# A change to a kernel

A Trainium2 kernel in raw Bass. Each change is traced through the code before it is run; then its result is given, and at the end why.

## The inputs

The reference program's inputs, by name, type and shape:

~~~text
x: float32 [32, 128, 1024]
ctx_4096: float32 [32, 128, 1024]
L0_xattn_Wq: float32 [128, 128]
L0_xattn_bq: float32 [128]
L0_xattn_Wk: float32 [128, 128]
L0_xattn_bk: float32 [128]
L0_xattn_Wv: float32 [128, 128]
L0_xattn_bv: float32 [128]
L0_xattn_Wo: float32 [128, 128]
L0_xattn_bo: float32 [128]
L0_xattn_gn_w: float32 [128]
L0_xattn_gn_b: float32 [128]
L1_xattn_Wq: float32 [1024, 1024]
L1_xattn_Aq: float32 [1024, 16]
L1_xattn_Bq: float32 [16, 1024]
L1_xattn_Wk: float32 [1024, 256]
L1_xattn_Ak: float32 [1024, 16]
L1_xattn_Bk: float32 [16, 256]
L1_xattn_Wv: float32 [1024, 256]
L1_xattn_Av: float32 [1024, 16]
L1_xattn_Bv: float32 [16, 256]
L1_xattn_Wo: float32 [1024, 1024]
L1_xattn_Ao: float32 [1024, 16]
L1_xattn_Bo: float32 [16, 1024]
~~~

## The kernel

This version passes the check below. Parts that the changes do not touch are left out, as marked.

~~~python
from contextlib import ExitStack
import concourse.bass as bass
from concourse import mybir
F32 = mybir.dt.float32
F32R = mybir.dt.float32r
BF16 = mybir.dt.bfloat16
ALU = mybir.AluOpType
ACT = mybir.ActivationFunctionType
AX_X = mybir.AxisListType.X
P = 128
BANK = 512
DMA = 16
def xattn_two_layers(nc, x, ctx_4096, ctx_turned, first_layer, wkv_in, w_units, factors_kv, factors_q, factors_o, out):
    B, E, L = x.shape
# ... lines 15 to 23 left out
    NQ = NKV // GQ
# ... lines 25 to 27 left out
    GB = 4
# ... lines 29 to 32 left out
    SCORE0 = float(E) ** -0.5
# ... lines 34 to 37 left out
    with ExitStack() as ctx:
# ... lines 39 to 41 left out
        def sb(name, shape, dt=F32):
            size = 4
            for n in shape[1:]:
                size *= n
            a = at[0]
            at[0] = a + (size + 31) // 32 * 32
            assert at[0] <= end, (name, at[0], end)
            return nc.alloc_sbuf_tensor_at(name, shape, dt, offset=a)
# ... lines 50 to 66 left out
        x_in[0] = sb("x_in0", [P, L])
        y_in[1] = sb("y_in1", [P, L])
        x_in[1] = sb("x_in1", [P, L])
        yT[1] = sb("yT1", [P, NC, 2, P], F32R)
        x_hi = sb("x_hi", [P, L], F32R)
        x_lo = sb("x_lo", [P, L], F32R)
        h_out = [sb(f"h_out{i}", [P, L]) for i in range(2)]
# ... lines 74 to 78 left out
        COLS = {"kv": 2 * KV, "q": HID, "o": HID}
        lora, lora_raw = {}, {}
        def factor_tiles(table, name, dt, *which):
# ... lines 82 to 102 stand in the diff
        bn = sb("bn", [P, 2, 6])
        st, st2, both_st, mv, dev, ve, rstd = (
            norm[:, 0:1], norm[:, 1:2], norm[:, 0:2], norm[:, 2:4], norm[:, 4:5], norm[:, 5:6], norm[:, 6:7])
        xbias, nm, gsc, gbi = ([norm[:, 8 + 2 * k + i:9 + 2 * k + i] for i in range(2)] for k in range(4))
# ... lines 107 to 114 left out
        SCORE_ROWS, STACK_ROWS, LSE_ROWS = slice(0, 3 * HD), slice(0, 3 * HD + 2), slice(3 * HD, 3 * HD + 2)
        BOTH_ROWS, THIRD_ROWS = slice(0, 2 * HD), slice(2 * HD, 3 * HD)
# ... lines 117 to 166 left out
        def f32(ap):
            return ap.bitcast(F32)
        wqT0, wkT0, woT0 = (w0T[:, i * P:(i + 1) * P] for i in range(3))
# ... lines 170 to 181 stand in the diff
            *(f"score_in{i}" for i in range(4)),
            "score_keys0", "score_keys1", *(f"again_in{i}" for i in range(4)), "rows_in0", "rows_in1", "v_in0", "v_in1", "sc_mm", "max", "neg", "exp",
# ... lines 184 to 187 left out
        CONST = {n: i + 1 for i, n in enumerate((
            "ident_zero", "mask_zero", "ident", "above", "mask", "half", "avg", "stats"))}
# ... lines 190 to 194 left out
        def unit_of(b):
            return FIRST_Q + b - 1
# ... lines 197 to 200 left out
        LATE_STATS = B - 3
# ... lines 202 to 215 left out
        def raw_out(n):
            return DMA * len(range(FIRST_O + (n - FIRST_O) % RAW, n + 1, RAW))
# ... lines 218 to 229 stand in the diff
        for n in range(NC):
            small["prep", n] = bank((4, 5, 0, 1)[n % 4])
            if n >= 4:
                small_freed["prep", n] = ("prep_merged", n - 3)
        for b in range(B - 1):
            small["kT", b] = bank(3)[:, 2 * P:4 * P]
            if b:
                small_freed["kT", b] = ("kT", b)
# ... lines 238 to 242 left out
        PRODUCT_SLOTS = {i: (m, part) for m, both in enumerate(((0, 1), (2, 3), (4, 5), (7, 8), (9, 10), (11, 12), (13, 15)))
                         for part, i in enumerate(both)}
# ... lines 245 to 248 left out
        LOG_GROUPS = ((0, 1, 2, 3), (4, 5), (6,), (7,))
# ... lines 250 to 368 left out
        def log_columns(chunk):
            first = LOG_GROUPS[chunk][0] % GB * GB * NQ
            return slice(first, first + GB * NQ * len(LOG_GROUPS[chunk]))
# ... lines 372 to 376 left out
            return bank(turn_bank(i)).rearrange("p (c n) -> p c n", c=GROUP)
        def op_part(m, part):
# ... lines 379 to 384 stand in the diff
                    name, count = small_freed[key]
                    pe.wait_ge(S[name], count)
                return small[key]
            def wait_yT(b, half):
                pe.wait_ge(S["yT_lo"], 2 * b + half + 1)
            def prep_product(n):
                m, c, half = units[n]
                ps = small_bank("prep", n)
# ... lines 393 to 397 left out
                pe.matmul(ps, lora[m][FACTOR_ROWS, c * P:(c + 1) * P],
                          lora[m][FACTOR_ROWS, HID + half * BANK:HID + (half + 1) * BANK],
                          start=True, stop=True).then_inc(S["prep_mm"], 1)
            def gram_products(b):
                if b:
                    pe.wait_ge(S["gram_m"], b)
                    pe.wait_ge(S["gram_h"], b)
# ... lines 405 to 409 left out
                m.then_inc(S["gram_mm"], 1)
            def kv_products(b, chunks):
                final = NC - 1
                for c in chunks:
                    if c == 0 and b:
                        pe.wait_ge(S["kv"], b)
                    if b == 0:
                        wait_yT(0, c // 4)
                        pe.wait_ge(S["wkv_lo_dve" if c in LOWER else "wkv_lo_pool"],
                                   (LOWER if c in LOWER else POOL_LOWER).index(c) + 1)
                    for part, w in ((0, wkv_hi), (0, wkv_lo), (1, wkv_hi)):
                        first = c == 0 and part == 0 and w is wkv_hi
                        m = pe.matmul(bank(2), yT[b % 2][:, c, part, :], w[:, c, :], start=first,
                                      stop=c == final and part == 1)
                    if c == final:
                        m.then_inc(S["kv_mm"], 1)
            def turn_gram(b):
                ps = small_bank("gram", b)
# ... lines 428 to 442 stand in the diff
                pe.wait_ge(S["gram"], b + 1)
                pe.matmul(ps[:, 0:P], gram[:], wkT0, start=True, stop=True).then_inc(S["t1_mm"], 1)
# ... lines 445 to 453 stand in the diff
                pe.matmul(ps[:, 0:P], att[:], woT0, start=True, stop=True).then_inc(S["n1_mm"], 1)
            def mix_product(b):
                ps = small_bank("mix", b)
                pe.wait_ge(S["n1"], b + 1)
                pe.matmul(ps[:, 0:P], wv0[:], n1[:], start=True, stop=True)
                pe.matmul(ps[:, P:P + 1], n1[:], bv_col, start=True, stop=True).then_inc(S["mix_mm"], 1)
            def turn_k(b):
                ps = small_bank("kT", b)
                pe.wait_ge(S["kv_keys"], b + 1)
                for c in range(KV // P):
                    m = pe.transpose(ps[:, c * P:(c + 1) * P], kv_sb[b % 2][:, c * P:(c + 1) * P], ident[:])
                m.then_inc(S["kT_mm"], 1)
            def mixed_x(b):
                if b == 0:
                    pe.wait_ge(S["prep_merged"], NC)
# ... lines 469 to 472 left out
                pe.wait_ge(S["mix_hi"], b + 1)
                for part, xs in ((0, x_hi), (0, x_lo), (1, x_hi)):
                    if part:
                        pe.wait_ge(S["mix_lo"], b + 1)
                    elif xs is x_hi:
                        pe.wait_ge(S["x_hi"], b + 1)
                    else:
                        pe.wait_ge(S["x_lo"], b + 1)
# ... lines 481 to 484 left out
                m.then_inc(S["mx_mm"], 1)
            def turn_h(i):
# ... lines 487 to 489 left out
                elif turn_bank(i) == 3:
                    pe.wait_ge(S["gram_m"], B)
                    pe.wait_ge(S["gram_h"], B)
                    pe.wait_ge(S["kT"], B - 1)
# ... lines 494 to 560 left out
            def scores(n):
                k, g = divmod(n, GQ)
                place = score_place[n]
                if n == 0:
                    pe.wait_ge(S["h"], B)
                    pe.wait_ge(S["kT"], B)
                    pe.wait_ge(S["ve"], B)
# ... lines 568 to 577 left out
            def turn_log(chunk):
# ... lines 579 to 587 left out
                for i in range(len(LOG_GROUPS[chunk])):
                    first = columns.start + i * GB * NQ
# ... lines 590 to 620 left out
            pe.wait_ge(S["const"], CONST["ident"])
# ... lines 622 to 628 left out
            prep_product(6)
            t1_product(0)
            kv_products(0, (0,))
# ... lines 632 to 637 stand in the diff
            kv_products(0, (7,))
            mix_product(0)
            for b in range(1, B):
                last = b == B - 1
                gram_products(b)
                kv_products(b, (0,))
                turn_gram(b)
                kv_products(b, (1,))
                t1_product(b)
# ... lines 647 to 652 stand in the diff
                    turn_h(0)
                kv_products(b, (4,))
                n1_product(b)
                kv_products(b, (5,))
# ... lines 657 to 670 stand in the diff
            turn_k(B - 1)
            for w in range(END):
# ... lines 673 to 678 left out
                elif w < QUERY_SLOTS:
# ... lines 680 to 699 left out
        def scalar_program(act):
# ... lines 701 to 708 left out
            def round_yT(b, half=None):
                if b >= B:
                    return
                if b >= 2:
                    act.wait_ge(S["kv_mm"], b - 1)
                    act.wait_ge(S["gram_mm"], b - 1)
                act.wait_ge(S[f"yT_in{b % 2}"], DMA * (b // 2 + 1))
                of = yT_chunks(half)
                act.copy(yT[b % 2][:, of, 0, :], yT_in[b % 2][:, of, :]).then_inc(S["yT_hi"], 1)
            def prep_round(n):
# ... lines 719 to 724 left out
                act.wait_ge(S["prep_merged"], n + 1)
# ... lines 726 to 735 left out
            def begin_gram(b):
                if b:
                    act.wait_ge(S["gram_turn"], b)
                    act.wait_ge(S["gram_h"], b)
                act.wait_ge(S["gram_mm"], b + 1)
                act.copy(gram_mixed[:], bank(3)[:, P:2 * P]).then_inc(S["gram_m"], 1)
            def split_x(b):
                act.wait_ge(S[f"x_in{b % 2}"], DMA * (b // 2 + 1))
                if b:
                    act.wait_ge(S["mx_mm"], b)
                act.copy(x_hi[:], x_in[b % 2][:]).then_inc(S["x_hi"], 1)
            def sum_y(b):
                if b >= B:
                    return
                if b >= 2:
                    act.wait_ge(S["t1"], b - 1)
# ... lines 752 to 764 stand in the diff
            def softmax0(b):
                act.wait_ge(S["s_neg"], b + 1)
                act.activation(att[:], att[:], ACT.Exp, bias=att_stat[:, 1:2], scale=1.0,
# ... lines 768 to 774 stand in the diff
                if b >= 2:
                    act.wait_ge(S[f"h_out{b % 2}"], DMA * (b // 2))
                act.wait_ge(S["gbi"], b + 1)
                act.activation(h_out[b % 2][:], mixed_banks(b)[:], ACT.Identity, bias=gbi[b % 2],
                               scale=gsc[b % 2]).then_inc(S["h"], 1)
# ... lines 780 to 786 left out
            def evacuate_kT(b):
# ... lines 788 to 790 left out
                act.copy(kT_sb[b % 2][:, :, 0, :], small["kT", b][:, 0:KV].rearrange("p (q t) -> p q t", q=NQ)).then_inc(S["kT_hi"], 1)
# ... lines 792 to 811 left out
            def probabilities(n):
# ... lines 813 to 819 left out
                act.activation(probT[:, n % PROBS, :], again_bank(n), ACT.Exp, scale=SCORE1).then_inc(S["st_exp"], 1)
# ... lines 821 to 833 left out
            prep_round(0)
            begin_gram(0)
# ... lines 836 to 842 stand in the diff
            softmax0(0)
            round_yT(1, 0)
# ... lines 845 to 849 left out
            for b in range(1, B):
                last = b == B - 1
# ... lines 852 to 859 stand in the diff
                    write_h(b - 3)
                evacuate_kT(b - 1)
# ... lines 862 to 867 stand in the diff
                evacuate_n1(b)
                split_x(b)
                if b > 1 and unit_of(b - 1) < FIRST_O:
                    prep_round(unit_of(b - 1))
# ... lines 872 to 897 left out
        def vector_program(dve):
            def lower_part(m, rows, of):
                return dve.tensor_tensor(lora[m][rows, of], lora_raw[m][rows, of], f32(lora[m][rows, of]), ALU.subtract)
            def lower_a(m):
                dve.wait_ge(S["lora_a_hi"], 3)
                lower_part(m, A_LOWER, slice(0, HID)).then_inc(S["lora_a_lo"], 1)
            def lower_b(m):
                dve.wait_ge(S["lora_b_hi"], MODULES[m])
                lower_part(m, B_LOWER, slice(HID, HID + COLS[m])).then_inc(S["lora_b_lo"], 1)
            def rest_yT(b, half):
                if b >= B:
                    return
                dve.wait_ge(S["yT_hi"], 2 * b + half + 1 if b < 2 else b + 3)
                of = yT_chunks(half)
                dve.tensor_tensor(yT[b % 2][:, of, 1, :], yT_in[b % 2][:, of, :], f32(yT[b % 2][:, of, 0, :]),
                                  ALU.subtract).then_inc(S["yT_lo"], 1)
            def prep_merge(n):
                raw = raw_piece(n)
                if n < FIRST_Q:
                    if n % 2 == 0:
                        dve.wait_ge(S[f"wkv_in{n // 2}"], DMA)
                else:
                    dve.wait_ge(S[f"w_raw{raw_of(n)}"], raw_in(n))
                dve.wait_ge(S["prep_mm"], n + 1)
                dve.scalar_tensor_tensor(raw, small["prep", n], LORA_SCALE, raw, ALU.mult, ALU.add).then_inc(S["prep_merged"], 1)
            def begin_gram(b):
                if b:
                    dve.wait_ge(S["t1_mm"], b)
                dve.wait_ge(S["gram_m"], b + 1)
                dve.tensor_tensor(gram[:], bank(3)[:, 0:P], gram_mixed[:], ALU.add).then_inc(S["gram_h"], 1)
            def finish_gram(b):
                dve.wait_ge(S["gram_h"], b + 1)
                dve.wait_ge(S["gram_turn"], b + 1)
                dve.tensor_tensor(gram[:], small["gram", b][:, 0:P], gram[:], ALU.add).then_inc(S["gram"], 1)
# ... lines 932 to 938 stand in the diff
                dve.wait_ge(S["mx_mm"], b + 1)
                for half in range(2):
                    dve.bn_stats(bn[:, half, :], mixed_banks(b)[:, half * BANK:(half + 1) * BANK]).then_inc(S["bn"], 1)
                dve.wait_ge(S["bn"], 2 * (b + 1))
# ... lines 943 to 959 stand in the diff
                dve.tensor_scalar(ve, var, EPS, None, ALU.add).then_inc(S["ve"], 1)
            def norm_scale(b):
                if b >= 2:
                    dve.wait_ge(S["h"], b - 1)
                dve.wait_ge(S["pow"], b + 1)
                dve.tensor_scalar(gsc[b % 2], rstd, gnw_col, None, ALU.mult).then_inc(S["gsc"], 1)
# ... lines 966 to 978 stand in the diff
                dve.wait_ge(S["s_max"], b + 1)
                dve.tensor_scalar(att_stat[:, 1:2], att_stat[:, 0:1], -1.0, None, ALU.mult).then_inc(S["s_neg"], 1)
            def softmax0_end(b):
# ... lines 982 to 984 left out
                dve.tensor_scalar(att[:], att[:], att_stat[:, 3:4], None, ALU.mult).then_inc(S["att"], 1)
            def add_mix(b):
                ps = small["mix", b]
                dve.wait_ge(S["mix_mm"], b + 1)
                dve.tensor_tensor(mix[:], ps[:, 0:P], ident[:], ALU.add).then_inc(S["mix"], 1)
                dve.tensor_tensor(xbias[b % 2], ps[:, P:P + 1], bo_col, ALU.add).then_inc(S["xbias"], 1)
            def rest_mix(b):
                dve.wait_ge(S["mix_hi"], b + 1)
                dve.tensor_tensor(mix_split[:, 1, :], mix[:], f32(mix_split[:, 0, :]), ALU.subtract).then_inc(S["mix_lo"], 1)
            def split_hT(i):
                hi, lo = hT_tile(i)
                if i >= 8:
# ... lines 997 to 1002 left out
                    dve.tensor_scalar(hi, turned(i), 1.0, None, ALU.mult).then_inc(S["hT_hi"], 1)
                dve.wait_ge(S["hT_hi"], i + 1)
                dve.tensor_tensor(lo, turned(i), f32(hi), ALU.subtract).then_inc(S["hT_lo"], 1)
            def rest_kT(b):
                dve.wait_ge(S["kT_hi"], b + 1)
                dve.tensor_tensor(kT_sb[b % 2][:, :, 1, :], small["kT", b][:, 0:KV].rearrange("p (q t) -> p q t", q=NQ),
                                  f32(kT_sb[b % 2][:, :, 0, :]), ALU.subtract).then_inc(S["kT"], 1)
            def split_q(u):
# ... lines 1011 to 1013 left out
                if u == 0:
                    dve.wait_ge(S["mx_mm"], B)
# ... lines 1016 to 1021 left out
                dve.tensor_scalar(hi, made, 1.0, None, ALU.mult).then_inc(S["q_hi"], 1)
                dve.wait_ge(S["q_hi"], u + 1)
                dve.tensor_tensor(lo, made, f32(hi), ALU.subtract).then_inc(S["q_lo"], 1)
            def maxima(n):
# ... lines 1026 to 1037 left out
                dve.tensor_scalar(negs[:, n % RING, :], largest, -SCORE1, None, ALU.mult).then_inc(S["neg"], 1)
            def log_sums(chunk):
# ... lines 1040 to 1042 left out
                dve.scalar_tensor_tensor(top, part, 1.0 / SCORE1, top, ALU.mult, ALU.add).then_inc(S["lse"], 1)
# ... lines 1044 to 1056 left out
            def out_lo(m, half):
# ... lines 1058 to 1061 left out
                dve.tensor_tensor(wo[m][1][:, of, :], wo_raw[m][:, of, :], f32(wo[m][0][:, of, :]),
                                  ALU.subtract).then_inc(S["wo_lo"], 1)
            def split_op(pair, m):
# ... lines 1065 to 1078 left out
                dve.tensor_scalar(op_part(m, 0), tile, 1.0, None, ALU.mult).then_inc(S["op_hi"], 1)
                dve.wait_ge(S["op_hi"], PRODUCTS * pair + m + 1)
                dve.tensor_tensor(op_part(m, 1), tile, f32(op_part(m, 0)), ALU.subtract).then_inc(S["op_lo"], 1)
            def combine(pair, which):
                a11, a12, a21, a22 = (c_sb[:, i, :] for i in range(4))
                if which == 1:
                    dve.wait_ge(S["c"], 4 * pair + 4)
                    dve.wait_ge(S["op_lo"], PRODUCTS * pair + 1)
                    dve.tensor_tensor(a11, a11, a21, ALU.subtract).then_inc(S["comb"], 1)
                elif which == 2:
# ... lines 1089 to 1091 left out
                    dve.tensor_tensor(s2_sb[:], a22, a11, ALU.subtract).then_inc(S["comb"], 1)
                elif which == 3:
                    dve.wait_ge(S["comb"], 4 * pair + 2)
                    dve.tensor_tensor(a21, a21, a22, ALU.add).then_inc(S["comb"], 1)
                else:
                    dve.wait_ge(S["op_lo"], PRODUCTS * pair + 2)
                    dve.wait_ge(S["comb"], 4 * pair + 3)
                    dve.tensor_tensor(a12, a12, s2_sb[:], ALU.subtract).then_inc(S["comb"], 1)
            def add_out(pair, which):
# ... lines 1101 to 1108 left out
                if (pair, which) == LAST_PRODUCT:
                    for half, columns in enumerate(halves):
# ... lines 1111 to 1113 left out
                        dve.tensor_tensor(h_blk[block][:, columns], out_bank(pair, which - half)[:, columns],
                                          h_blk[block][:, columns], ALU.add).then_inc(S["o"], 1)
                else:
                    dve.wait_ge(S["o_mm"], products + which + 1)
                    dve.tensor_tensor(h_blk[block][:], made, h_blk[block][:], ALU.add).then_inc(S["o"], 1)
                    if (pair, which) == (PAIRS - 1, 4):
                        dve.wait_ge(S["h_blk3"], DMA * PAIRS)
                        dve.tensor_tensor(h_blk[3][:, halves[1]], made[:, halves[1]], h_blk[3][:, halves[1]],
                                          ALU.add).then_inc(S["o"], 1)
            def prep_lower(n):
                raw, hi, lo = prep_parts(n)
                dve.wait_ge(S["prep_hi"], n + 1)
                dve.tensor_tensor(lo, raw, f32(hi), ALU.subtract).then_inc(S["wkv_lo_dve"], 1)
            lower_b("kv")
            dve.wait_ge(S["lora_a_hi"], 1)
            lower_part("kv", A_LOWER, slice(0, BANK)).then_inc(S["lora_a_dve"], 1)
            rest_yT(0, 0)
            rest_yT(0, 1)
            prep_merge(0)
# ... lines 1133 to 1141 stand in the diff
            prep_merge(3)
            finish_gram(0)
            prep_merge(4)
            evacuate_t1(0)
            prep_merge(5)
# ... lines 1147 to 1152 stand in the diff
            prep_lower(7)
            rest_yT(1, 0)
            rest_yT(1, 1)
            add_mix(0)
            lower_a("q")
            for b in range(1, B):
                last = b == B - 1
                begin_gram(b)
                finish_gram(b)
                evacuate_t1(b)
                if b == 1:
# ... lines 1164 to 1169 stand in the diff
                if b == 1:
                    lower_b("q")
                partition_stats(b - 1)
                rest_yT(b + 1, 0)
                if last:
# ... lines 1175 to 1191 stand in the diff
                    split_hT(3)
            rest_kT(B - 1)
            partition_stats(B - 1)
            for w in range(END + 1):
# ... lines 1196 to 1199 left out
                if w == 2:
                    deviation(B - 1)
                if w == 3:
                    norm_factors(B - 1)
                if w == 4:
                    norm_scale(B - 1)
                if w == 5:
                    prep_merge(N_UNITS - 1)
# ... lines 1208 to 1246 left out
        def gpsimd_program(pool):
            pool.memset(ident[:], 0.0).then_inc(S["const"], 1)
            pool.memset(score_bias[:], 0.0).then_inc(S["const"], 1)
            pool.wait_ge(S["const"], CONST["ident_zero"])
            pool.affine_select(out=ident[:], in_=ident[:], compare_op=ALU.not_equal, fill=1.0, base=0,
                               pattern=[[-1, P]], channel_multiplier=1).then_inc(S["const"], 1)
            mask = score_bias[:].rearrange("p (b e) -> p b e", b=H0)
            pool.wait_ge(S["const"], CONST["mask_zero"])
            pool.affine_select(out=mask, in_=mask, compare_op=ALU.is_ge, fill=OFF_BLOCK, base=0,
                               pattern=[[-D0, H0], [0, D0]], channel_multiplier=1).then_inc(S["const"], 1)
            pool.wait_ge(S["const"], CONST["above"])
# ... lines 1258 to 1264 stand in the diff
                pool.wait_ge(S["prep_hi"], n + 1)
                pool.tensor_tensor(lo, raw, f32(hi), ALU.subtract).then_inc(S["wkv_lo_pool" if n < FIRST_Q else "prep_lo"], 1)
            def out_sum(made, a, b):
                for c in range(GROUP):
                    done = pool.tensor_tensor(made[:, c, :], a[:, c, :], b[:, c, :], ALU.subtract)
# ... lines 1270 to 1286 left out
            def power(b):
                pool.wait_ge(S["ve"], b + 1)
                pool.tensor_tensor(rstd, ve, minus_half[:], ALU.pow).then_inc(S["pow"], 1)
            def lower_a(m, first=0):
                of = slice(first, HID)
                pool.wait_ge(S["lora_a_hi"], {"kv": 2, "o": 4}[m])
                pool.tensor_tensor(lora[m][A_LOWER, of], lora_raw[m][A_LOWER, of], f32(lora[m][A_LOWER, of]),
                                   ALU.subtract).then_inc(S["lora_a_lo"], 1)
                pool.wait_ge(S["lora_a_lo"], MODULES[m])
            def lower_b(m):
                of = slice(HID, HID + COLS[m])
                pool.wait_ge(S["lora_b_hi"], MODULES[m])
                pool.tensor_tensor(lora[m][B_LOWER, of], lora_raw[m][B_LOWER, of], f32(lora[m][B_LOWER, of]),
                                   ALU.subtract).then_inc(S["lora_b_lo"], 1)
                pool.wait_ge(S["lora_b_lo"], MODULES[m])
# ... lines 1302 to 1315 stand in the diff
                if b == 2:
                    pool.wait_ge(S["x_lo"], b + 1)
                    lower_a("o")
                if b == 5:
                    pool.wait_ge(S["x_lo"], b + 1)
                    lower_b("o")
                if b > 1 and unit_of(b - 1) < FIRST_O:
                    prep_rest(unit_of(b - 1))
                if b - 1 >= LATE_STATS:
# ... lines 1325 to 1331 left out
        def sync_program(sp):
            def load_factor(m):
                sp.dma_start(lora_raw[m][FACTOR_ROWS, :], FACTORS[m]).then_inc(S[f"lora_in_{m}"], DMA)
            def load_yT(b):
                if b >= B:
                    return
                if b >= 2:
                    sp.wait_ge(S["yT_lo"], 2 * (b - 1))
                sp.dma_start(yT_in[b % 2][:], ctx_turned[b]).then_inc(S[f"yT_in{b % 2}"], DMA)
            def load_y(b):
                if b >= B:
                    return
                if b >= 2:
                    sp.wait_ge(S["ysum"], b - 1)
                sp.dma_start(y_in[b % 2][:], ctx_4096[b]).then_inc(S[f"y_in{b % 2}"], DMA)
            def load_x(b):
                if b >= B:
                    return
                if b >= 2:
                    sp.wait_ge(S["x_hi"], b - 1)
                    sp.wait_ge(S["x_lo"], b - 1)
# ... lines 1353 to 1362 left out
            def finish_unit(n):
                m, c, half = units[n]
                if m == "o":
                    sp.wait_ge(S["prep_merged"], n + 1)
# ... lines 1367 to 1374 left out
            def write_kv(b):
                sp.wait_ge(S["kv"], b + 1)
                sp.wait_ge(S["kT"], b + 1)
# ... lines 1378 to 1596 left out
def stacked(parts):
    import numpy as np
    (a0, b0) = parts[0]
    rank, cols = a0.shape[1], sum(b.shape[1] for _, b in parts)
    block = np.zeros((32, a0.shape[0] + cols), a0.dtype)
# ... lines 1602 to 1606 left out
    return np.concatenate([block] * 3)
def laid_out(inputs):
    import numpy as np
    w = {n[3:].replace("xattn_", ""): np.asarray(a) for n, a in inputs.items() if n.startswith("L1")}
    w0 = {n[3:].replace("xattn_", ""): np.asarray(a) for n, a in inputs.items() if n.startswith("L0")}
# ... lines 1612 to 1618 stand in the diff
        return rows.reshape(2, 4, 4, 32, -1).transpose(0, 2, 1, 3, 4).reshape(size, -1)
    halves_q = w["Wq"].reshape(size // P, P, 2, BANK).transpose(0, 2, 1, 3)
# ... lines 1621 to 1623 left out
    return {"x": inputs["x"], "ctx_4096": y, "ctx_turned": y.reshape(len(y), P, -1, P).transpose(0, 3, 2, 1),
            "first_layer": first, "wkv": wkv, "w_units": np.stack(units),
            "factors_kv": stacked([(w["Ak"], w["Bk"]), (w["Av"], w["Bv"])]), "factors_q": stacked([(w["Aq"], w["Bq"])]),
            "factors_o": stacked([(heads_last(w["Ao"]), w["Bo"])])}
def kernel(**inputs):
    import numpy as np
# ... lines 1630 to 1642 left out
~~~

## The check

Each version is built for the chip and then run in the instruction-level simulator with its race detector on. The run must end, and the outputs must be finite and agree with the reference within bounds. A version can fail by a data race, a semaphore race, a deadlock, NaN or inf, wrong values, a read of memory that it has not written, or a refusal by the build. The simulator fills memory that was never written with NaN and refuses most reads of bytes that still belong to an earlier tile.

## Change 1, to the kernel above

~~~diff
--- before.py
+++ after.py
@@ -82,21 +82,23 @@
             for m in which:
                 table[m] = sb(f"{name}_{m}", [P, HID + COLS[m]], dt)
         factor_tiles(lora, "lora", F32R, "kv", "o")
-        ones_avg = sb("ones_avg", [P, P])
-        first = sb("first", [P, 6 * P + 5])
-        w0T, wv0, bqk = first[:, 0:3 * P], first[:, 3 * P:4 * P], first[:, 4 * P:6 * P].rearrange("p (a n) -> p a n", a=2)
+        ones_avg = sb("ones_avg", [P, P], F32R)
+        first = sb("first", [P, 5 * P + 5])
+        w0T, wv0, bk_row = first[:, 0:3 * P], first[:, 3 * P:4 * P], first[:, 4 * P:5 * P]
         score_bias = sb("score_bias", [P, P])
-        bq_col, bv_col, bo_col, gnw_col, gnb_col = (first[:, 6 * P + i:6 * P + i + 1] for i in range(5))
-        bq_scaled = sb("bq_scaled", [P, 1])
+        bq_col, bv_col, bo_col, gnw_col, gnb_col = (first[:, 5 * P + i:5 * P + i + 1] for i in range(5))
+        bq_scaled = sb("bq_scaled", [P, 2])
         minus_half = sb("minus_half", [P, 1])
         y_sum = sb("y_sum", [P, 2])
         gram_mixed = sb("gram_mixed", [P, P])
         gram = sb("gram", [P, P])
         t1 = sb("t1", [P, P])
-        s_bq = sb("s_bq", [P, P])
+        y_keys = sb("y_keys", [P, P])
+        averaged = sb("averaged", [P, 2, 2 + P], F32R)
+        stat_sums = sb("stat_sums", [P, 2])
         att = sb("att", [P, P])
         n1 = sb("n1", [P, P])
-        mix = sb("mix", [P, P])
+        mix = n1
         mix_split = sb("mix_split", [P, 2, P], F32R)
         att_stat = sb("att_stat", [P, 4])
         norm = sb("norm", [P, 16])
@@ -170,12 +172,12 @@
         S = {n: ctx.enter_context(nc.semaphore(n)) for n in (
             "const", "y_in0", "y_in1", "yT_in0", "yT_in1", "x_in0", "x_in1", "w_raw0", "w_raw1", "w_raw2", "first_in", "lora_in_kv", "lora_in_q", "lora_in_o",
             *(f"wkv_in{i}" for i in range(4)), "lora_a_hi", "lora_b_hi", "lora_a_dve", "lora_a_lo", "lora_b_lo",
-            "bq_scaled", "score_bias",
+            "bq_scaled", "score_bias", "u_full", "u_hi", "u_lo", "u_mm", "u_low", "u_bias",
             "prep_mm", "prep_merged", "prep_hi", "wkv_lo_pool", "wkv_lo_dve", "prep_lo",
             "wo_out0", "wo_out1", "wo_out2",
-            "yT_hi", "yT_lo", "ysum", "gram_mm", "gram_m", "gram_h", "gram_turn", "gram", "t1_mm", "t1", "sbq",
+            "yT_hi", "yT_lo", "ysum", "gram_mm", "gram_m", "gram_h", "gram_turn", "gram", "t1_mm", "t1",
             "s_mm", "s_sb", "s_max", "s_neg", "s_exp", "s_rec", "att", "n1_mm", "n1", "mix_mm",
-            "mix", "mix_hi", "mix_lo", "xbias", "x_hi", "x_lo", "mx_mm", "bn", "agg", "st",
+            "mix", "mix_hi", "mix_lo", "xbias", "x_hi", "x_lo", "mx_mm", "bn", "agg", "st", "st_hi", "st_lo", "st_sum",
             "st1_mm", "dev", "nm", "st2", "st2_mm", "ve", "pow", "gsc", "gbi", "h", "kv_mm",
             "kv", "kv_keys", "kT_mm", "kT_hi", "kT", "h_out0", "h_out1", "kv_out0", "kv_out1", "stack_ones",
             "h_in0", "h_in1", "hT_mm", "hT_hi", "hT_lo", "q_mm", "q_hi", "q_lo", "q_out0", "q_out1",
@@ -218,12 +220,14 @@
         small_uses = []
         for b in range(B):
             small_uses += [(("gram", b), "gram", b + 1), (("t1", b), "t1", b + 1), (("s", b), "s_sb", b + 1),
+                           *([(("u", b), "u_bias", b + 1)] if b < 2 else []),
                            (("n1", b), "n1", b + 1), (("mix", b), "xbias", b + 1)]
             if b:
-                small_uses += [(("st", b - 1), "nm", b), (("prep", unit_of(b)), "prep_merged", unit_of(b) + 1)]
+                small_uses += [(("prep", unit_of(b)), "prep_merged", unit_of(b) + 1),
+                               (("st", b - 1), *(("u_bias", b + 2) if b + 1 < B else ("st_sum", b)))]
             if b - 1 >= LATE_STATS:
                 small_uses.append((("var", b - 1), "ve", b))
-        small_uses += [(("kT", B - 1), "kT", B), (("st", B - 1), "nm", B), (("var", B - 1), "ve", B),
+        small_uses += [(("kT", B - 1), "kT", B), (("st", B - 1), "st_sum", B), (("var", B - 1), "ve", B),
                        (("prep", N_UNITS - 1), "prep_merged", N_UNITS)]
         small = {key: bank(6 + i % 2) for i, (key, _, _) in enumerate(small_uses)}
         small_freed = {key: small_uses[i - 2][1:] for i, (key, _, _) in enumerate(small_uses) if i >= 2}
@@ -379,6 +383,8 @@
             return op[m][:, part, :, :].rearrange("p j n -> p (j n)")
         def yT_chunks(half):
             return slice(0, NC) if half is None else slice(4 * half, 4 * half + 4)
+        def averages(ps, of):
+            return ps[:, 0:2 * (2 + P)].rearrange("p (a n) -> p a n", a=2)[:, :, of]
         def tensor_program(pe):
             def small_bank(*key):
                 if key in small_freed:
@@ -428,15 +434,22 @@
                 pe.wait_ge(S["gram_m"], b + 1)
                 pe.transpose(ps[:, 0:P], gram_mixed[:], ident[:]).then_inc(S["gram_turn"], 1)
             def stats_product(b):
+                of = slice(0, 2 + P if b + 2 < B else 2)
                 ps = small_bank("st", b)
+                pe.wait_ge(S["st_lo"], b + 1)
+                if b + 2 < B:
+                    pe.wait_ge(S["u_lo"], b + 3)
+                pe.matmul(averages(ps, of), ones_avg[:], averaged[:, :, of], start=True, stop=True).then_inc(S["st1_mm"], 1)
+            def bias_product(b):
+                of = slice(2, 2 + P)
+                ps = small_bank("u", b)
                 pe.wait_ge(S["const"], CONST["stats"])
-                pe.wait_ge(S["st"], b + 1)
-                pe.wait_ge(S["st2"], b)
-                pe.matmul(ps[:, 0:2], ones_avg[:], both_st, start=True, stop=True).then_inc(S["st1_mm"], 1)
+                pe.wait_ge(S["u_lo"], b + 1)
+                pe.matmul(averages(ps, of), ones_avg[:], averaged[:, :, of], start=True, stop=True).then_inc(S["u_mm"], 1)
             def var_product(b):
                 ps = small_bank("var", b)
                 pe.wait_ge(S["st2"], b + 1)
-                pe.matmul(ps[:, 0:1], ones_avg[:], st2, start=True, stop=True).then_inc(S["st2_mm"], 1)
+                pe.matmul(ps[:, 0:1], f32(ones_avg[:]), st2, start=True, stop=True).then_inc(S["st2_mm"], 1)
             def t1_product(b):
                 ps = small_bank("t1", b)
                 pe.wait_ge(S["first_in"], DMA)
@@ -445,9 +458,7 @@
             def score_product(b):
                 ps = small_bank("s", b)
                 pe.wait_ge(S["t1"], b + 1)
-                pe.matmul(ps[:, 0:P], wqT0, t1[:], start=True, stop=False)
-                pe.wait_ge(S["sbq"], b + 1)
-                pe.matmul(ps[:, 0:P], s_bq[:], wkT0, start=False, stop=True).then_inc(S["s_mm"], 1)
+                pe.matmul(ps[:, 0:P], wqT0, t1[:], start=True, stop=True).then_inc(S["s_mm"], 1)
             def n1_product(b):
                 ps = small_bank("n1", b)
                 pe.wait_ge(S["att"], b + 1)
@@ -632,6 +643,7 @@
             prep_product(7)
             kv_products(0, (1,))
             score_product(0)
+            bias_product(0)
             kv_products(0, (2, 4, 3))
             kv_products(0, (6, 5))
             n1_product(0)
@@ -647,6 +659,8 @@
                 turn_k(b - 1)
                 kv_products(b, (2,))
                 score_product(b)
+                if b == 1:
+                    bias_product(1)
                 mixed_x(b - 1)
                 kv_products(b, (3,))
                 if last:
@@ -657,14 +671,14 @@
                 if last:
                     turn_h(1)
                 mix_product(b)
-                stats_product(b - 1)
                 kv_products(b, (6,))
                 prep_product(unit_of(b))
+                stats_product(b - 1)
                 if last:
                     turn_h(2)
+                kv_products(b, (7,))
                 if b - 1 >= LATE_STATS:
                     var_product(b - 1)
-                kv_products(b, (7,))
                 if last:
                     turn_h(3)
             mixed_x(B - 1)
@@ -752,13 +766,21 @@
                 act.wait_ge(S[f"y_in{b % 2}"], DMA * (b // 2 + 1))
                 act.activation(lora["kv"][:, 0:HID] if b else x_hi[:], y_in[b % 2][:], ACT.Copy,
                                accum_out=y_sum[:, b % 2:b % 2 + 1]).then_inc(S["ysum"], 1)
-            def scale_bias(b):
-                if b:
-                    act.wait_ge(S["s_mm"], b)
-                else:
+            def scale_keys(b):
+                if b >= B:
+                    return
+                if b == 0:
                     act.wait_ge(S["first_in"], DMA)
                 act.wait_ge(S["ysum"], b + 1)
-                act.activation(s_bq[:], bqk[:, 0, :], ACT.Copy, scale=y_sum[:, b % 2:b % 2 + 1]).then_inc(S["sbq"], 1)
+                if b:
+                    act.wait_ge(S["u_lo"], b)
+                act.activation(y_keys[:], wkT0, ACT.Copy, scale=y_sum[:, b % 2:b % 2 + 1]).then_inc(S["u_full"], 1)
+                if b > 2:
+                    act.wait_ge(S["st1_mm"], b - 2)
+                elif b:
+                    act.wait_ge(S["u_mm"], b)
+                act.activation(averaged[:, 0, 2:2 + P], wkT0, ACT.Copy,
+                               scale=y_sum[:, b % 2:b % 2 + 1]).then_inc(S["u_hi"], 1)
             def round_mix(b):
                 act.wait_ge(S["mix"], b + 1)
                 act.copy(mix_split[:, 0, :], mix[:]).then_inc(S["mix_hi"], 1)
@@ -768,7 +790,7 @@
                                accum_out=att_stat[:, 2:3]).then_inc(S["s_exp"], 1)
             def evacuate_n1(b):
                 if b:
-                    act.wait_ge(S["mix_mm"], b)
+                    act.wait_ge(S["mix_lo"], b)
                 act.wait_ge(S["n1_mm"], b + 1)
                 act.copy(n1[:], small["n1", b][:, 0:P]).then_inc(S["n1"], 1)
             def write_h(b):
@@ -836,7 +858,7 @@
             prep_round(1)
             sum_y(0)
             prep_round(2)
-            scale_bias(0)
+            scale_keys(0)
             for n in range(3, NC):
                 prep_round(n)
             round_factor("q", False)
@@ -852,8 +874,8 @@
                 begin_gram(b)
                 if b == 1:
                     sum_y(1)
+                    scale_keys(1)
                     round_mix(0)
-                scale_bias(b)
                 if b == 2:
                     round_factor("o", False)
                 if b >= 3:
@@ -862,6 +884,7 @@
                 round_yT(b + 1)
                 softmax0(b)
                 sum_y(b + 1)
+                scale_keys(b + 1)
                 if last:
                     write_h(b - 2)
                     round_hT(0)
@@ -932,7 +955,7 @@
             def evacuate_t1(b):
                 dve.wait_ge(S["ysum"], b + 1)
                 dve.wait_ge(S["t1_mm"], b + 1)
-                dve.scalar_tensor_tensor(t1[:], bqk[:, 1, :], y_sum[:, b % 2:b % 2 + 1], small["t1", b][:, 0:P],
+                dve.scalar_tensor_tensor(t1[:], bk_row, y_sum[:, b % 2:b % 2 + 1], small["t1", b][:, 0:P],
                                          ALU.mult, ALU.add).then_inc(S["t1"], 1)
             def partition_stats(b):
                 dve.wait_ge(S["xbias"], b + 1)
@@ -943,17 +966,32 @@
                 dve.bn_aggr(mv, bn[:].rearrange("p a b -> p (a b)")).then_inc(S["agg"], 1)
                 dve.wait_ge(S["agg"], b + 1)
                 dve.tensor_scalar(st, mv[:, 0:1], xbias[b % 2], None, ALU.add).then_inc(S["st"], 1)
+                if b:
+                    dve.wait_ge(S["st1_mm"], b)
+                else:
+                    dve.wait_ge(S["const"], CONST["stats"])
+                dve.wait_ge(S["st"], b + 1)
+                dve.wait_ge(S["st2"], b)
+                dve.tensor_scalar(averaged[:, 0, 0:2], both_st, 1.0, None, ALU.mult).then_inc(S["st_hi"], 1)
+                dve.wait_ge(S["st_hi"], b + 1)
+                dve.tensor_tensor(averaged[:, 1, 0:2], both_st, f32(averaged[:, 0, 0:2]), ALU.subtract).then_inc(
+                    S["st_lo"], 1)
             def deviation(b):
-                mean = small["st", b][:, 0:1]
+                mean = stat_sums[:, 0:1]
                 dve.wait_ge(S["st1_mm"], b + 1)
+                if b:
+                    dve.wait_ge(S["nm"], b)
+                dve.tensor_reduce(stat_sums[:], averages(small["st", b], slice(0, 2)).rearrange("p a n -> p n a"), AX_X,
+                                  ALU.add).then_inc(S["st_sum"], 1)
+                dve.wait_ge(S["st_sum"], b + 1)
                 dve.tensor_tensor(dev, st, mean, ALU.subtract).then_inc(S["dev"], 1)
                 dve.tensor_tensor(nm[b % 2], xbias[b % 2], mean, ALU.subtract).then_inc(S["nm"], 1)
                 dve.wait_ge(S["dev"], b + 1)
                 dve.tensor_scalar(st2, dev, dev, mv[:, 1:2], ALU.mult, ALU.add).then_inc(S["st2"], 1)
             def norm_factors(b):
                 if b < LATE_STATS:
-                    dve.wait_ge(S["st1_mm"], b + 2)
-                    var = small["st", b + 1][:, 1:2]
+                    dve.wait_ge(S["st_sum"], b + 2)
+                    var = stat_sums[:, 1:2]
                 else:
                     dve.wait_ge(S["st2_mm"], b - LATE_STATS + 1)
                     var = small["var", b][:, 0:1]
@@ -966,13 +1004,28 @@
                 dve.wait_ge(S["nm"], b + 1)
                 dve.wait_ge(S["gsc"], b + 1)
                 dve.tensor_scalar(gbi[b % 2], nm[b % 2], gsc[b % 2], gnb_col, ALU.mult, ALU.add).then_inc(S["gbi"], 1)
-            def softmax0_begin(b):
+            def bias_scores(b):
+                if b >= B:
+                    return
+                upper, lower = (averages(small["st", b - 2] if b >= 2 else small["u", b], slice(2, 2 + P))[:, part, :]
+                                for part in range(2))
                 if b:
                     dve.wait_ge(S["n1_mm"], b)
                 else:
                     dve.wait_ge(S["score_bias"], 1)
+                if b >= 2:
+                    dve.wait_ge(S["st1_mm"], b - 1)
+                else:
+                    dve.wait_ge(S["u_mm"], b + 1)
+                dve.scalar_tensor_tensor(att[:], lower, bq_scaled[:, 1:2], score_bias[:], ALU.mult, ALU.add).then_inc(
+                    S["u_low"], 1)
+                dve.wait_ge(S["u_low"], b + 1)
+                dve.scalar_tensor_tensor(att[:], upper, bq_scaled[:, 1:2], att[:], ALU.mult, ALU.add).then_inc(
+                    S["u_bias"], 1)
+            def softmax0_begin(b):
+                dve.wait_ge(S["u_bias"], b + 1)
                 dve.wait_ge(S["s_mm"], b + 1)
-                dve.scalar_tensor_tensor(att[:], small["s", b][:, 0:P], SCORE0, score_bias[:],
+                dve.scalar_tensor_tensor(att[:], small["s", b][:, 0:P], SCORE0, att[:],
                                          ALU.mult, ALU.add).then_inc(S["s_sb"], 1)
                 dve.wait_ge(S["s_sb"], b + 1)
                 dve.tensor_reduce(att_stat[:, 0:1], att[:], AX_X, ALU.max).then_inc(S["s_max"], 1)
@@ -1133,9 +1186,10 @@
             prep_merge(1)
             dve.wait_ge(S["const"], CONST["mask"])
             dve.wait_ge(S["first_in"], DMA)
-            dve.tensor_scalar(bq_scaled[:], bq_col, SCORE0 * L, None, ALU.mult).then_inc(S["bq_scaled"], 1)
-            dve.wait_ge(S["bq_scaled"], 1)
-            dve.scalar_tensor_tensor(score_bias[:], bqk[:, 1, :], bq_scaled[:], score_bias[:],
+            for i, n in enumerate((L, P)):
+                dve.tensor_scalar(bq_scaled[:, i:i + 1], bq_col, SCORE0 * n, None, ALU.mult).then_inc(S["bq_scaled"], 1)
+            dve.wait_ge(S["bq_scaled"], 2)
+            dve.scalar_tensor_tensor(score_bias[:], bk_row, bq_scaled[:, 0:1], score_bias[:],
                                      ALU.mult, ALU.add).then_inc(S["score_bias"], 1)
             begin_gram(0)
             prep_merge(2)
@@ -1147,6 +1201,7 @@
             prep_merge(6)
             prep_merge(7)
             prep_lower(3)
+            bias_scores(0)
             softmax0_begin(0)
             prep_lower(5)
             softmax0_end(0)
@@ -1164,6 +1219,8 @@
                     rest_mix(0)
                 if b - 2 == LATE_STATS:
                     norm_scale(b - 2)
+                if b == 1:
+                    bias_scores(1)
                 softmax0_begin(b)
                 rest_kT(b - 1)
                 softmax0_end(b)
@@ -1175,17 +1232,18 @@
                     split_hT(0)
                 add_mix(b)
                 rest_yT(b + 1, 1)
-                if 0 <= b - 2 < LATE_STATS:
-                    norm_factors(b - 2)
-                deviation(b - 1)
                 if last:
                     split_hT(1)
                 rest_mix(b)
+                deviation(b - 1)
+                if 0 <= b - 2 < LATE_STATS:
+                    norm_factors(b - 2)
+                bias_scores(b + 1)
                 if 0 <= b - 2 < LATE_STATS:
                     norm_scale(b - 2)
+                prep_merge(unit_of(b))
                 if b - 1 >= LATE_STATS:
                     norm_factors(b - 1)
-                prep_merge(unit_of(b))
                 if last:
                     split_hT(2)
                     norm_scale(b - 1)
@@ -1258,7 +1316,7 @@
             pool.affine_select(out=mask, in_=mask, compare_op=ALU.is_ge, fill=OFF_BLOCK, base=D0 - 1,
                                pattern=[[D0, H0], [0, D0]], channel_multiplier=-1).then_inc(S["const"], 1)
             pool.memset(minus_half[:], -0.5).then_inc(S["const"], 1)
-            pool.memset(ones_avg[:], 1.0 / P).then_inc(S["const"], 1)
+            pool.memset(f32(ones_avg[:]), 1.0 / P).then_inc(S["const"], 1)
             pool.memset(norm[:], 0.0).then_inc(S["const"], 1)
             def prep_rest(n):
                 raw, hi, lo = prep_parts(n)
@@ -1302,14 +1360,25 @@
             def lower_x(b):
                 pool.wait_ge(S["x_hi"], b + 1)
                 pool.tensor_tensor(x_lo[:], x_in[b % 2][:], f32(x_hi[:]), ALU.subtract).then_inc(S["x_lo"], 1)
+            def lower_keys(b):
+                if b >= B:
+                    return
+                pool.wait_ge(S["u_full"], b + 1)
+                pool.wait_ge(S["u_hi"], b + 1)
+                pool.tensor_tensor(averaged[:, 1, 2:2 + P], y_keys[:], f32(averaged[:, 0, 2:2 + P]),
+                                   ALU.subtract).then_inc(S["u_lo"], 1)
             pool.wait_ge(S["const"], CONST["stats"])
             pool.wait_ge(S["yT_lo"], 2)
             lower_a("kv", BANK)
             pool.wait_ge(S["score_bias"], 1)
             for n in POOL_LOWER:
                 prep_rest(n)
+                if n == 2:
+                    lower_keys(0)
             lower_x(0)
+            lower_keys(1)
             for b in range(1, B):
+                lower_keys(b + 1)
                 if 0 <= b - 2 < LATE_STATS:
                     power(b - 2)
                 lower_x(b)
@@ -1612,7 +1681,7 @@
     y = np.asarray(inputs["ctx_4096"])
     size = y.shape[2]
     first = np.concatenate([w0["Wq"].T, w0["Wk"].T, w0["Wo"].T, w0["Wv"],
-                            np.broadcast_to(w0["bq"], (P, P)), np.broadcast_to(w0["bk"], (P, P)),
+                            np.broadcast_to(w0["bk"], (P, P)),
                             np.stack([w0[n] for n in ("bq", "bv", "bo", "gn_w", "gn_b")], axis=1)], axis=1)
     wkv = np.concatenate([w["Wk"], w["Wv"]], axis=1).reshape(size // P, P, -1).transpose(1, 0, 2)
     def heads_last(rows):
~~~

### Trace

1. The hunks, in order:
   - Tiles: `ones_avg` becomes F32R, `first` loses one P block, and `bq_scaled` gets two columns. `y_keys`, `averaged` [P,2,130] and `stat_sums` arrive, `s_bq` goes, and `mix = n1`.
   - Semaphores: `u_*` and `st_hi/st_lo/st_sum` in, `sbq` out.
   - `small_uses`: `u` for b<2, `st` after `prep`, and new freeing counts on banks 6/7.
   - `averages` view. PE: `stats_product` carries keys, `bias_product` is new, `var_product` reads through `f32`, `score_product` is one matmul, call order changes.
   - ACT: `scale_keys` replaces `scale_bias`; `evacuate_n1` waits `mix_lo`.
   - DVE: `bk_row`, split of `both_st`, `tensor_reduce` into `stat_sums`, `bias_scores`, accumulating `softmax0_begin`, reordered tail of the iteration.
   - Pool: bitcast memset and `lower_keys`. Host: `first` drops broadcast `bq`.

2. Space. `first` goes from 3104 to 2592 bytes (-512), `s_bq` -512, `y_keys` +512, `averaged` 1040 rounded to 1056, `stat_sums` +32, `mix` -512, and `bq_scaled` stays 32. The net is +64 bytes per partition. The lines that set `end` are left out, so the total cannot be formed; growth is small.

3. Is the arithmetic the same? The old second matmul gave bq[m]·Σk ysum[k]·wkT[k,n]. The new one averages wkT·ysum over 128 partitions, and `bq_scaled[:, 1:2]` = SCORE0·P·bq restores the sum and the scale. `upper` and `lower` are both added, then `softmax0_begin` adds SCORE0·s. `score_bias` keeps SCORE0·L·bq through column 0. The host order Wq, Wk, Wo, Wv, bk, five columns matches offsets 0..5P+5. Equal up to rounding; the hi/lo split keeps the low part.

4. Bank rotation. Indices: gram0 0, t1 1, s 2, u0 3, n1 4, mix 5; gram1 6, t1 7, s 8, u1 9, n1 10, mix 11, prep 12, st0 13; gram2 14, t1 15. PE issues in exactly this order: `score_product`, `bias_product`, n1, mix, prep, stats. mix0 waits `u_bias` 1, where both reads of u0 have ended. t1_2 waits `u_bias` 3, raised by `bias_scores(2)` in iteration 1, after `deviation(0)` read st0. With LATE_STATS = B-3 and B = 8 as `LOG_GROUPS` implies, st5 frees on `u_bias` 8 from `bias_scores(7)`, and st6, which carries no keys, frees on `st_sum` 7. var5 frees on `ve` 6 and var6 on 7, matching the `norm_factors` calls. A `st` use spans 260 fp32 columns, under 512, so one bank.

5. Who writes `averaged` before each read? Columns 2: are written by ACT (`u_hi`) and by Pool after `u_hi` (`u_lo`). `bias_product(0)` waits `u_lo` 1, `bias_product(1)` 2, and `stats_product(b)` b+3, which is key b+2. `bias_scores(b)` reads st(b-2) for b≥2: same key. Overwrite: `scale_keys(1)` waits `u_mm` 1, `scale_keys(2)` `u_mm` 2, `scale_keys(3)` `st1_mm` 1 = `stats_product(0)`, the reader of key 2; `scale_keys(7)` waits 5 = `stats_product(4)`, the reader of key 6. `y_keys` is rewritten only after `u_lo` b. Columns 0:2 are rewritten after `st1_mm` b, the previous reader. Closed on both halves.

6. Startup deadlock? `bias_product(0)` needs `lower_keys(0)`, called only if 2 is in `POOL_LOWER`. DVE calls `prep_lower` on 3, 5 and 7 only, so 2 falls to Pool. `scale_keys(0)` follows `prep_round(2)`, fed by `prep_merge(2)`; `score_product(0)` needs `t1` 1, raised before `prep_merge(5)`. Pool's wait for `score_bias` is met early by DVE. No edge returns to `bias_product(0)`.

7. Iteration 1. ACT: `begin_gram(1)`, `sum_y(1)`, `scale_keys(1)` (`u_lo` 1, `u_mm` 1, both from the prologue), `round_mix(0)`. Pool reaches `lower_keys(1)` after `lower_x(0)`, needing `x_hi` 1; the first `split_x` call is in left-out lines. DVE waits `u_mm` 2 after `rest_mix(0)`; PE issues `bias_product(1)` ahead of `mixed_x(0)`, so it does not await the mix. Closed as far as printed.

8. Middle trip, b=3. Pool does `lower_keys(4)` before `power(1)`. `scale_keys(4)` follows `softmax0(3)` and waits `st1_mm` 2, from the trip before. `stats_product(2)` needs `u_lo` 5, exactly this one. `power(1)` waits `ve` 2, from DVE after `deviation(2)`, which needs the stats product; Pool's key work stands in front of it, so no cycle. `mixed_x(2)` needs `lower_x(2)` of the preceding trip.

9. Last trips. b=6: PE runs `stats_product(5)`, kv 7, `var_product(5)`; var5 waits `prep_merged` for unit_of(6), and DVE now does `prep_merge` before `norm_factors(5)`, so no deadlock. `norm_scale(4)` comes before `norm_factors(5)` overwrites `ve`, and its `pow` 5 wait covers Pool's read. b=7: `lower_keys(8)` and `scale_keys(8)` return; `stats_product(6)` takes two columns and no `u_lo`.

10. Does `mix = n1` clobber something? `add_mix(b)` writes after `mix_mm` b+1, attached to the second of the two matmuls that read `n1`; the Trainium skill says matmuls complete in program order. `round_mix` reads on ACT, `rest_mix` reads after `mix_hi`, and `evacuate_n1(b)` waits `mix_lo` b before writing. `rest_mix(b-1)` is issued in trip b-1 (for b=1, before `softmax0_begin(1)`), so the wait is reachable. Moving `rest_mix` ahead of `deviation` needs only `mix_hi`. The later `round_mix` call is left out.

11. Does the statistics chain keep values? `partition_stats(b)` waits `st` b+1 and `st2` b, then rounds [st(b), st2(b-1)]. For b=0 st2 is zero from Pool's memset, covered by the `CONST["stats"]` wait. `deviation` reduces over a, giving [mean, var]; `norm_factors(b-2)` after `deviation(b-1)` reads st2(b-2)'s average with `st_sum` ≥ b. The next reduce waits `nm`, and the read of column 1 lies on the same DVE stream a trip earlier with completed waits between. `var_product(5)`'s read of st2 ends before `deviation(6)` through `st2_mm` 1.

12. `att`: `bias_scores(b+1)` waits `n1_mm` b+1 before overwriting, then `u_low`, `u_bias` and `s_sb` chain the same-engine reads, which the Trainium skill says a DRAIN does not make safe. The one PSUM input per instruction is legal; Pool touches only SBUF.

13. Operand legality. F32R matmuls have runs of 2, 128 or 130, all even, with output starts at byte 0 or 8. `ones_avg` is memset through an fp32 view; 1/128 is exact. The Trainium skill does not say whether a builder check minds an fp32-view producer. No printed line refuses it.

14. Weighing: no fault found. The riskiest new accesses are the shared `averaged` columns and the aliased `n1`; `act.wait_ge(S["st1_mm"], b - 2)` and `act.wait_ge(S["mix_lo"], b)` close them. Residual risk sits in the 64 extra bytes and the fp32-view memset feeding an F32R operand. The forecast is a pass.

Verdict before the run: it passes the check (chance of passing: 80 in 100).

### Result

The version passed the check. It also gave the right result on a Trainium2 chip.

## Why change 1 passed

A near version deadlocked:

~~~text
DeadlockException: Deadlock detected!
simulate(): machine quiescent with 12 timeline(s) still parked — deadlock:
  Core 0: DVE waits for PE, PE waits for DVE.
  Core 0: DVE is stuck at I-14831 (TensorScalarPtr, kernel.py:998): st2_mm (Sem177) is 0 and must be >= 1. PE I-2594 (Matmult, kernel.py:452) would add 1, but comes 1 instruction after I-2593, where PE is stuck; 2 more instructions would add to it.
  Core 0: PE is stuck at I-2593 (EventSemaphore, just before kernel.py:452): prep_merged (Sem132) is 37 and must be >= 38. DVE I-14834 (TensorScalarPtr, kernel.py:945) would add 1, but comes 2 instructions after I-14831, where DVE is stuck; 2 more instructions would add to it.
[cut]
~~~

From that version to this one:

~~~diff
--- before.py
+++ after.py
@@ -677,7 +677,7 @@
                 if last:
                     turn_h(2)
+                kv_products(b, (7,))
                 if b - 1 >= LATE_STATS:
                     var_product(b - 1)
-                kv_products(b, (7,))
                 if last:
                     turn_h(3)
@@ -1242,7 +1242,7 @@
                 if 0 <= b - 2 < LATE_STATS:
                     norm_scale(b - 2)
+                prep_merge(unit_of(b))
                 if b - 1 >= LATE_STATS:
                     norm_factors(b - 1)
-                prep_merge(unit_of(b))
                 if last:
                     split_hT(2)
~~~

The easiest place to break was the order of rotating PSUM banks 6 and 7. `small_uses` now lists `prep` before `st`, so `("var", b - 1)` stands two entries after `("prep", unit_of(b))`. `small_freed` therefore makes `var_product` wait for `prep_merged` of that unit. Before the change that place held `st`, freed by `nm`, so `norm_factors` could run before `prep_merge`.

In the near version DVE ran `norm_factors(b - 1)` first. It waited for `st2_mm` 1, which `var_product` raises. PE stood before that matmul, waiting for `prep_merged` 38, while DVE's `prep_merge` came two instructions after its own stuck one. The message names this cycle. Taking `FIRST_Q` as 8, 38 is `unit_of(30) + 1`, the first trip with `b - 1 >= LATE_STATS` for B = 32.

The passing version places `prep_merge(unit_of(b))` before `if b - 1 >= LATE_STATS: norm_factors(b - 1)`, so DVE frees the bank before waiting for its next user. The rule comes from the code and the message: the wait that frees a slot must be met without the slot's next user. Moving `kv_products(b, (7,))` ahead of `var_product` only places PE work before the wait; that move alone was not run.

The trace in hindsight. Step 9 decided it: `var_product` waits for `prep_merged` and DVE now does `prep_merge` first. Its mechanism is right, its trips are wrong. Step 4's "B = 8 as `LOG_GROUPS` implies" is false: the groups appear to be units of `GB = 4` batches, and the message's 38 agrees with B = 32. So in step 4 "st5 frees on `u_bias` 8" as the last such case should be st29 on `u_bias` 32. Step 4's next claims are false for the same reason: st6 carries keys and frees on `u_bias` 9, the `st` without keys inside the loop is st30 on `st_sum` 31, and the late entries are var29 on `ve` 30 and var30 on `ve` 31, not var5 and var6. In step 9, "`lower_keys(8)` and `scale_keys(8)` return" is false, since 8 is below 32; 32 returns. "`stats_product(6)` takes two columns" is false: it takes 130, and the first with two is 30. `var_product(5)`, also in step 11, does not exist; the first is 29. Steps 6, 7 and 10 rested partly on left-out lines. The pass settles the space and fp32-view memset doubts.

To carry over. When a change reorders entries of a rotating bank list, recompute which semaphore frees each later entry, and check on the first trip of every conditional user that the consumer engine raises it before waiting for that user's result.
